# A change to a kernel

A Trainium2 kernel in Tile for eight cores. Each change is traced through the code before it is run; then its result is given, and at the end why.

## The inputs

From the reference program:

~~~python
kernel_name = 'mk_adaln_d1_jaxref_r4_3e8f2e'
~~~

The reference program's inputs, by name, type and shape, before any split over the cores:

~~~text
L0_attn_x: bfloat16 [4, 512, 512]
L0_attn_Wxproj: bfloat16 [257, 512]
L0_attn_Winproj: bfloat16 [128, 512]
L0_attn_Woutproj: bfloat16 [512, 128]
L0_attn_conv_w: bfloat16 [512, 1, 4]
L0_attn_conv_b: bfloat16 [512]
L0_attn_A_log: bfloat16 [128]
L0_attn_D: bfloat16 [512]
L0_ffn_w_router: bfloat16 [2, 512]
L0_ffn_w_fc: bfloat16 [2, 2048, 512]
L0_ffn_w_proj: bfloat16 [2, 512, 2048]
L0_c: bfloat16 [4, 512]
L0_wmod: bfloat16 [512, 3072]
~~~

## The kernel

This version passes the check below.

~~~python
import numpy as np
import concourse.bass as bass
import concourse.tile as tile
from concourse import mybir
from concourse.kernels.custom_comms.mesh import tile_mesh_alltoall_device
from concourse.libnrt import PhysicalAddress, get_dma_mask_from_physical
F32 = mybir.dt.float32
BF16 = mybir.dt.bfloat16
F16 = mybir.dt.float16
I32 = mybir.dt.int32
AF = mybir.ActivationFunctionType
ALU = mybir.AluOpType
ET = mybir.EngineType
L, D, S, H = 512, 512, 128, 2048
T = 256
DT = D // 128
HT = H // 128
BLK = 32
NS = 256 + BLK
XB = 128 - BLK
EPS = 1e-5
HM_SCALE = 1.0 / 64
PIECES = ((0, 1, 0, 256), (1, 2, 0, 256), (0, 1, 256, 512), (1, 2, 256, 512))
def input_shard_spec():
    b = ("core_a", "core_b")
    return {"L0_attn_x": (b, None, None), "L0_wmod": (None, b + ("hbm",))}
def kernel(tc, ins, outs):
    nc = tc.nc
    out = outs[0]
    g = lambda n: ins["L0_" + n]
    x, cvec, wmod = g("attn_x"), g("c"), g("wmod")
    Wx, Win, Wout = g("attn_Wxproj"), g("attn_Winproj"), g("attn_Woutproj")
    conv_w, conv_b, A_log, Dv = g("attn_conv_w"), g("attn_conv_b"), g("attn_A_log"), g("attn_D")
    w_r, w_fc, w_pj = g("ffn_w_router"), g("ffn_w_fc"), g("ffn_w_proj")
    V, A, G, P, SP = nc.vector, nc.scalar, nc.gpsimd, nc.tensor, nc.sync
    with (
        tc.sbuf_pool(name="sb", bufs=1) as sb,
        tc.sbuf_pool(name="wk", bufs=3) as wk,
        tc.psum_pool(name="ps", bufs=8) as ps,
    ):
        def psum(shape, dt=F32, name="ps"):
            return ps.tile(shape, dt, tag="bank", name=name)
        def st(shape, dt, name):
            return sb.tile(shape, dt, name=name)
        res = [st([128, j1 - j0, hi - lo], BF16, f"res{i}") for i, (j0, j1, lo, hi) in enumerate(PIECES)]
        every = [st([128, 8, j1 - j0, hi - lo], BF16, f"every{i}") for i, (j0, j1, lo, hi) in enumerate(PIECES)]
        with tc.manual_schedule(), nc.allow_non_contiguous_dma(reason="tiny vectors"):
            A.preload_act_table_set("natural_log_exp_and_others")
            ct = st([16, 128], BF16, "ct")
            SP.dma_start(out=ct[:], in_=cvec.rearrange("b (k p) -> (b k) p", p=128))
            cw = st([128, DT, 4], BF16, "cw")
            G.dma_start(out=cw[:], in_=conv_w[:, 0, :].rearrange("(k p) t -> p k t", p=128))
            wsh = st([128, DT, 384], BF16, "wsh")
            A.dma_start(out=wsh[:], in_=wmod.rearrange("(k p) n -> p k n", p=128))
            pid = SP.partition_id()
            half = pid % 2
            xq = st([3, D], BF16, "xq")
            SP.dma_start(out=xq[:], in_=x[0][bass.ds(half * (T - 3), 3), :])
            xo = st([128, 2, D], BF16, "xo")
            SP.dma_start(out=xo[:], in_=x[0].rearrange("(n p) d -> p n d", p=128)[:, bass.ds(half * 2, 2), :])
            winn = st([128, D], BF16, "winn")
            SP.dma_start(out=winn[:], in_=Win[:, :])
            wo = st([128, DT, S], BF16, "wo")
            SP.dma_start(out=wo[:], in_=Wout.rearrange("(k p) s -> p k s", p=128))
            rows = [st([n, 128], BF16, f"rows{n}") for n in (12, 9)]
            ROWS = ((0, 0, 4, Wx[2 * S].rearrange("(k p) -> k p", p=128)),
                    (0, 4, 12, w_r.rearrange("e (k p) -> (e k) p", p=128)),
                    (1, 0, 4, conv_b.rearrange("(k p) -> k p", p=128)),
                    (1, 4, 8, Dv.rearrange("(k p) -> k p", p=128)),
                    (1, 8, 9, A_log.rearrange("(o p) -> o p", o=1)))
            vecs = [st([128, n], F32, f"vecs{n}") for n in (12, 9)]
            wd, wrc = vecs[0][:, 0:4], vecs[0][:, 4:12].rearrange("p (e k) -> p e k", e=2)
            cbf, dv, al = vecs[1][:, 0:4], vecs[1][:, 4:8], vecs[1][:, 8:9]
            def row_load(i):
                t, lo, hi, src = ROWS[i]
                SP.dma_start(out=rows[t][lo:hi, :], in_=src)
            def to_vecs(t):
                n = rows[t].shape[0]
                pt = psum([128, 12], BF16, "pvec")
                P.transpose(pt[:, 0:n], rows[t][:], idb[0:n, 0:n])
                return lambda: V.tensor_copy(vecs[t][:], pt[:, 0:n])
            row_load(0)
            row_load(1)
            wfn = st([128, 4, D], BF16, "wfn")
            SP.dma_start(out=wfn[:], in_=w_fc[0, 0:512, :].rearrange("(n p) d -> p n d", p=128))
            tb = np.zeros((8, 128, 9), np.float32)
            for r in range(8):
                tb[r, :, 8] = r % 2
                if r % 2 == 0:
                    tb[r, :, r + 1] = 1
            tbl = nc.inline_tensor(tb)
            who = st([128, 1, 9], F32, "who")
            SP.dma_start(out=who[:], in_=tbl[bass.ds(pid, 1), :, :].rearrange("a p o -> p a o"))
            flag = who[:, 0, 8:9]
            for i in range(2, 5):
                row_load(i)
            wfT = st([128, 2, DT, H], BF16, "wfT")
            wpT = [st([128, 2, HT, 256], BF16, f"wpT{c}") for c in range(2)]
            wxT = st([128, DT, 2 * S], BF16, "wxT")
            winT = st([128, DT, S], BF16, "winT")
            def wf_load(e, lo, hi):
                SP.dma_start_transpose(out=wfT[:, e, :, lo:hi], in_=w_fc[e, lo:hi, :])
            def wpc(e, ht, lo, hi):
                return wpT[lo // 256][:, e, ht, lo % 256:(hi - 1) % 256 + 1]
            def wp_load(e, lo, hi):
                SP.dma_start_transpose(out=wpT[lo // 256][:, e, :, lo % 256:(hi - 1) % 256 + 1], in_=w_pj[e, lo:hi, :])
            silu_e = st([16, 128], F32, "silu_e")
            A.activation(silu_e[:], ct[:], AF.Exp, scale=-1.0)
            A.activation(silu_e[:], silu_e[:], AF.Ln, bias=1.0)
            A.activation(silu_e[:], silu_e[:], AF.Exp, scale=-1.0)
            warm = st([128, 512], BF16, "warm")
            V.memset(warm[:], 0.25)
            iota = st([128, 2, NS], F16, "iota")
            for j in range(2):
                for c0, c1, s0 in ((0, 128, 0), (128, 256, 128 + BLK), (256, NS, 128)):
                    G.iota(iota[:, j, c0:c1], pattern=[[1, c1 - c0]], base=s0 - 128 * j,
                           channel_multiplier=-1, allow_small_or_imprecise_dtypes=True)
            tok = st([128, 2], F32, "tok")
            G.iota(tok[:], pattern=[[128, 2]], base=0, channel_multiplier=1, allow_small_or_imprecise_dtypes=True)
            nst = st([128, 2], F32, "nst")
            G.iota(nst[:], pattern=[[-128, 2]], base=NS, channel_multiplier=-1, allow_small_or_imprecise_dtypes=True)
            ones_h = st([128, 128], F16, "ones_h")
            G.memset(ones_h[:], 1.0)
            eps_t = st([128, 1], F32, "eps_t")
            G.memset(eps_t[:], EPS)
            ones_f = st([128, 128], F32, "ones_f")
            G.memset(ones_f[:], 1.0)
            mones = st([128, 128], F16, "mones")
            G.memset(mones[:], -1.0)
            zero = st([128, T], F32, "zero")
            G.memset(zero[:], 0.0)
            perm = st([128, 2, 384], BF16, "perm")
            G.memset(perm[:, :, NS:], 0.0)
            yt = [st([128, 2, 128], BF16, f"yt{c}") for c in range(2)]
            for c in range(2):
                G.memset(yt[c][:, :, BLK:], 0.0)
            R = st([128, DT, 4], F16, "R")
            G.memset(R[:, :, 2], 1.0)
            G.memset(R[:, :, 3], 0.0)
            id16 = st([128, 128], F16, "id16")
            V.tensor_scalar(id16[:], iota[:, 0, 0:128], 0.0, None, ALU.is_equal)
            idb = st([128, 128], BF16, "idb")
            V.tensor_copy(idb[:], id16[:])
            po = [psum([128, D], F32, f"po{j}") for j in range(2)]
            small = psum([128, 32], F32, "small")
            warm_b = psum([128, 512], F32, "warm_b")
            def warmup(n, pt=warm_b):
                for i in range(n):
                    P.matmul(pt[:], warm[:, 0:128], warm[:], start=True, stop=True, skip_group_check=True)
            warmup(7)
            sc = st([128, 4, DT], F16, "sc")
            scr = st([16, 128], F16, "scr")
            msend = st([128, 8, 3], F32, "msend")
            mod = st([128, 8, 3], F32, "mod")
            modc = mod[:].rearrange("p r m -> p (r m)")
            sa_, ca_, ga_, sb_, cb_, gb_ = [modc[:, 4 * i:4 * i + 4] for i in range(6)]
            dk = [st([128, 4, 128], F16, f"dk{d}") for d in range(DT)]
            def taps(d, eng=V, ks=range(4)):
                for k in ks:
                    eng.tensor_scalar(dk[d][:, k, :], id16[:], cwf[:, d, k:k + 1], None, ALU.mult)
            cwf = st([128, DT, 4], F32, "cwf")
            A.copy(cwf[:], cw[:])
            def taps_a(d, ks):
                for k in ks:
                    A.activation(dk[d][:, k, :], id16[:], AF.Copy, scale=cwf[:, d, k:k + 1])
            taps_a(0, range(4))
            taps_a(2, (0, 1))
            tri = st([128, 2, 128], F16, "tri")
            trc = st([128, 128], F16, "trc")
            V.tensor_scalar(trc[:], iota[:, 0, 0:128], 0.0, -1.0, ALU.is_ge, ALU.mult)
            def tri_j(j):
                V.tensor_scalar(tri[:, j, :], id16[:], nst[:, j:j + 1], None, ALU.mult)
                V.tensor_add(tri[:, j, :], tri[:, j, :], trc[:])
            tri_j(0)
            V.tensor_mul(scr[:], silu_e[:], ct[:])
            pt16 = psum([128, 16], F16, "tpc")
            P.transpose(pt16[:], scr[:], id16[0:16, 0:16])
            tri_j(1)
            st6 = st([128, 3, 6], F32, "st6")
            mvq = st([3, 2], F32, "mvq")
            V.bn_stats(st6[0:3, 2, :], xq[:])
            V.tensor_copy(sc[:].rearrange("p b k -> p (b k)"), pt16[:])
            V.bn_aggr(mvq[:], st6[0:3, 2, :])
            warmup(1)
            pm = psum([128, 3, 4], F32, "pm")
            for m in range(3):
                for k in range(DT):
                    P.matmul(pm[:, m, :], wsh[:, k, m * 128:(m + 1) * 128], sc[:, :, k], start=k == 0, stop=k == DT - 1)
            xT = st([128, DT, T], BF16, "xT")
            ptx = psum([128, DT, T], BF16, "ptx")
            for d in range(DT):
                for j in range(2):
                    P.transpose(ptx[:, d, j * 128:(j + 1) * 128], xo[:, j, d * 128:(d + 1) * 128], idb[:])
            vec0 = to_vecs(0)
            pwin = psum([128, DT, S], BF16, "pwin")
            for d in range(DT):
                P.transpose(pwin[:, d, :], winn[:, d * 128:(d + 1) * 128], idb[:])
            for j in range(2):
                P.matmul(po[j][:], idb[:], xo[:, j, :], start=True, stop=False, skip_group_check=True)
            warmup(1)
            V.bn_stats(st6[:, 0, :], xo[:, 0, :])
            for h in range(2):
                V.tensor_copy(msend[:, h::2, :], pm[:].rearrange("p m b -> p b m"))
            tile_mesh_alltoall_device(tc, mod[:], msend[:], replica_groups=[list(range(8))])
            SP.dma_start_transpose(out=wxT[:], in_=Wx[0:2 * S, :])
            wf_load(0, 512, 1536)
            n16 = st([128, 2, D], F16, "n16")
            nq = st([3, D], F16, "nq")
            mv1 = st([128, 2, 2], F32, "mv1")
            rs1 = st([128, 2], F32, "rs1")
            rsq = st([3, 1], F32, "rsq")
            V.bn_aggr(mv1[:, 0, :], st6[:, 0, :])
            V.bn_stats(st6[:, 1, :], xo[:, 1, :])
            V.bn_aggr(mv1[:, 1, :], st6[:, 1, :])
            vec0()
            def rstd(o, var, n=128):
                A.activation(o, var, AF.Ln, bias=eps_t[0:n, :])
                A.activation(o, o, AF.Exp, scale=-0.5)
            rstd(rs1[:, 0:1], mv1[:, 0, 1:2])
            rstd(rsq[:], mvq[:, 1:2], 3)
            rstd(rs1[:, 1:2], mv1[:, 1, 1:2])
            A.copy(winT[:], pwin[:])
            taps_a(2, (2, 3))
            V.tensor_scalar(n16[:, 0, :], xo[:, 0, :], mv1[:, 0, 0:1], rs1[:, 0:1], ALU.subtract, ALU.mult)
            V.tensor_scalar(nq[:], xq[:], mvq[:, 0:1], rsq[:], ALU.subtract, ALU.mult)
            ca1 = st([128, 4], F32, "ca1")
            V.tensor_scalar(ca1[:], ca_, 1.0, None, ALU.add)
            V.tensor_scalar(n16[:, 1, :], xo[:, 1, :], mv1[:, 1, 0:1], rs1[:, 1:2], ALU.subtract, ALU.mult)
            taps(3, G, (0, 1))
            wdr = st([128, DT, 128], BF16, "wdr")
            G.tensor_copy(wdr[:], wd.unsqueeze(2).to_broadcast([128, DT, 128]))
            taps(3, G, (2, 3))
            ptt = [psum([128, 2, T], F16, f"tp{i}") for i in range(2)]
            for j in range(2):
                for d in range(DT):
                    P.transpose(ptt[d % 2][:, d // 2, j * 128:(j + 1) * 128], n16[:, j, d * 128:(d + 1) * 128], id16[:])
            ptq = psum([128, DT, 4], F16, "tpq")
            for d in range(DT):
                P.transpose(ptq[:, d, 0:3], nq[:, d * 128:(d + 1) * 128], id16[0:3, 0:3])
            caf = st([128, 4], F32, "caf")
            V.tensor_scalar(caf[:], ca_, 1.0, flag, ALU.add, ALU.mult)
            saf = st([128, 4], F32, "saf")
            V.tensor_scalar(saf[:], sa_, flag, None, ALU.mult)
            hTa = st([128, DT, T + 4], F16, "hT")
            for d in range(DT):
                o, i = hTa[:, d, 3:3 + T], ptt[d % 2][:, d // 2, :]
                if d % 2 == 0:
                    V.tensor_scalar(o, i, ca1[:, d:d + 1], sa_[:, d:d + 1], ALU.mult, ALU.add)
                else:
                    A.activation(o, i, AF.Identity, scale=ca1[:, d:d + 1], bias=sa_[:, d:d + 1])
            taps_a(1, (0,))
            hq = st([128, DT, 3], F32, "hq")
            V.tensor_mul(hq[:], ptq[:, :, 0:3], caf[:].unsqueeze(2).to_broadcast([128, DT, 3]))
            V.tensor_add(hTa[:, :, 0:3], hq[:], saf[:].unsqueeze(2).to_broadcast([128, DT, 3]))
            wdc = st([128, DT], F32, "wdc")
            G.tensor_sub(wdc[:], wrc[:, 1, :], wrc[:, 0, :])
            sb1 = st([128, 8], F32, "sb1")
            G.tensor_copy(sb1[:, 0:4], sb_)
            G.tensor_scalar(sb1[:, 4:8], cb_, 1.0, None, ALU.add)
            wrj = st([128, 2, DT], F32, "wrj")
            G.tensor_mul(wrj[:, 0, :], sb1[:, 4:8], wdc[:])
            G.tensor_mul(wrj[:, 1, :], sb1[:, 0:4], wdc[:])
            taps(1, G, (1,))
            sp_ = st([128, 2], F32, "sp_")
            V.tensor_reduce(sp_[:], wrj[:], mybir.AxisListType.X, ALU.add)
            gsrc = modc.rearrange("p (x y) -> p x y", y=12)[:, :, 8:12]
            g2 = st([128, 2, 4], F32, "g2")
            gab = st([128, 2, 4], F32, "gab")
            gtmp = st([128, 2, 4], F32, "gtmp")
            V.tensor_scalar(g2[:], gsrc, 2.0, None, ALU.mult)
            V.tensor_scalar(gab[:], gsrc, 0.0, 0.5, ALU.is_ge, ALU.subtract)
            V.scalar_tensor_tensor(gtmp[:], g2[:], -1.0, g2[:], ALU.mult, ALU.max)
            V.scalar_tensor_tensor(gab[:], gtmp[:], 0.5, gab[:], ALU.max, ALU.mult)
            ga, gcl = gab[:, 0, :], gab[:, 1, :]
            to_vecs(1)()
            taps(1, V, (2, 3))
            gas = st([128, DT], F32, "gas")
            G.tensor_scalar(gas[:], ga, 1.0 / HM_SCALE, None, ALU.mult)
            dg = st([128, DT], F32, "dg")
            G.tensor_mul(dg[:], ga, dv)
            wog = st([128, DT, S], F16, "wog")
            def wog_d(eng, d):
                eng.tensor_scalar(wog[:, d, :], wo[:, d, :], gas[:, d:d + 1], None, ALU.mult)
            wog_d(G, 0)
            wog_d(G, 1)
            xc = [st([128, T], F16, f"xc{d}") for d in range(DT)]
            pd = psum([128, T], F32, "pd")
            for d in range(DT):
                P.matmul(pd[:], wdr[:, d, :], hTa[:, d, 3:T + 3], start=d == 0, stop=d == DT - 1)
            pS = small[:, 0:2]
            P.matmul(pS, ones_f[:], sp_[:], start=True, stop=True, skip_group_check=True)
            u = st([128, T], F32, "u")
            A.activation(u[:], pd[:], AF.Abs)
            A.activation(u[:], u[:], AF.Exp, scale=-1.0)
            A.activation(u[:], u[:], AF.Ln, bias=1.0)
            a_neg = st([128, 1], F32, "a_neg")
            A.activation(a_neg[:], al, AF.Exp)
            def conv(d):
                pt = psum([128, T], F32, "conv")
                for k in range(4):
                    P.matmul(pt[:], dk[d][:, k, :], hTa[:, d, k:k + T], start=k == 0, stop=k == 3)
                if d == 3:
                    A.activation(xc[d][:], pt[:], AF.Identity, bias=cbf[:, d:d + 1])
                else:
                    V.tensor_scalar(xc[d][:], pt[:], cbf[:, d:d + 1], None, ALU.add)
            def proj(pt, w, i):
                for d in (0, 2, 3, 1):
                    P.matmul(pt[:], w[:, d, :], i(d), start=d == 0, stop=d == 1)
            own = lambda d: hTa[:, d, 3:T + 3]
            delta = st([128, T], F32, "delta")
            dA = st([128, T], F32, "dA")
            conv(0)
            S01 = st([128, 2], F32, "S01")
            V.tensor_copy(S01[:], pS)
            S0m = st([128, 1], F32, "S0m")
            V.tensor_scalar(S0m[:], S01[:, 0:1], -1.0 / D, None, ALU.mult)
            conv(2)
            wrp = st([128, DT], F32, "wrp")
            G.tensor_scalar(wrp[:], wrj[:, 0, :], S0m[:], None, ALU.add)
            G.tensor_copy(R[:, :, 0], wrp[:])
            G.tensor_sub(R[:, :, 1], wrp[:], R[:, :, 0])
            RD32 = st([128, DT, 2], F32, "RD32")
            RD = st([128, DT, 4], F16, "RD")
            G.tensor_mul(RD32[:, :, 0], wrp[:], dg[:])
            G.tensor_copy(RD32[:, :, 1], dg[:])
            G.tensor_copy(RD[:, :, 0::2], RD32[:])
            G.tensor_sub(RD[:, :, 1::2], RD32[:], RD[:, :, 0::2])
            V.scalar_tensor_tensor(delta[:], pd[:], 0.0, u[:], ALU.max, ALU.add)
            conv(3)
            conv(1)
            V.tensor_scalar(a_neg[:], a_neg[:], -1.0, None, ALU.mult)
            wog_d(V, 2)
            wog_d(V, 3)
            A.activation(dA[:], delta[:], AF.Exp, scale=a_neg[:])
            wpn = st([128, H], BF16, "wpn")
            A.dma_start(out=wpn[:, 0:H // 2], in_=w_pj[0, 0:128, 0:H // 2])
            A.copy(xT[:], ptx[:])
            A.dma_start(out=wpn[:, H // 2:], in_=w_pj[0, 0:128, H // 2:])
            dD = st([128, DT, 128], F16, "dD")
            for d in range(2):
                G.tensor_scalar(dD[:, d, :], id16[:], dg[:, d:d + 1], None, ALU.mult)
            bup = st([128, T], F32, "bup")
            bu = st([128, T], F32, "bu")
            hs = st([128, T], F32, "hs")
            pB = psum([128, T], F32, "pB")
            proj(pB, wxT[:, :, 0:S], own)
            V.tensor_mul(bup[:], delta[:], pB[:])
            px = psum([128, T], F32, "px")
            proj(px, winT[:], lambda d: xc[d][:])
            V.tensor_mul(bu[:], px[:], bup[:])
            V.tensor_tensor_scan(hs[:], dA[:], bu[:], 0.0, ALU.mult, ALU.add)
            hsend = st([128, 8, 1], F32, "hsend")
            hrecv = st([128, 8, 1], F32, "hrecv")
            V.tensor_scalar(hsend[:, :, 0], who[:, 0, 0:8], hs[:, T - 1:T], None, ALU.mult)
            tile_mesh_alltoall_device(tc, hrecv[:], hsend[:], replica_groups=[list(range(8))])
            wf_load(0, 1536, 2048)
            wf_load(1, 0, 1024)
            wf_load(1, 1024, 2048)
            for p in ((0, 128, 256), (1, 0, 256), (0, 256, 512), (1, 256, 384), (1, 384, 512)):
                wp_load(*p)
            pC = psum([128, T], F32, "pC")
            proj(pC, wxT[:, :, S:2 * S], own)
            cum = st([128, T], F32, "cum")
            V.tensor_tensor_scan(cum[:], dA[:], zero[:], 1.0, ALU.mult, ALU.add)
            for d in range(2, DT):
                V.tensor_scalar(dD[:, d, :], id16[:], dg[:, d:d + 1], None, ALU.mult)
            cs = st([128, T], F32, "cs")
            A.activation(cs[:], pC[:], AF.Copy, scale=HM_SCALE)
            hml = st([128, T], F32, "hml")
            cm = st([128, T], F32, "cm")
            G.tensor_mul(hml[:], cs[:], hs[:])
            G.tensor_mul(cm[:], cs[:], cum[:])
            S0n = st([128, 3], F32, "S0n")
            A.activation(S0n[:, 2:3], S01[:, 1:2], AF.Abs)
            G.tensor_mul(S0n[:, 0:1], S01[:, 1:2], S0n[:, 2:3])
            G.tensor_scalar(S0n[:, 1:2], S0n[:, 0:1], EPS, None, ALU.mult)
            G.tensor_scalar(S0n[:, 0:1], S0n[:, 0:1], -1.0, None, ALU.mult)
            pv = small[:, 4:8]
            for d in range(DT):
                P.matmul(pv, wog[:, d, :], R[:, d, :], start=d == 0, stop=d == DT - 1, skip_group_check=True)
            v0 = st([128, 4], F32, "v0")
            A.copy(v0[:], pv)
            v32 = st([128, 2], F32, "v32")
            V.tensor_add(v32[:], v0[:, 0::2], v0[:, 1::2])
            vv = st([128, 4], F16, "vv")
            V.tensor_copy(vv[:, 0::2], v32[:])
            V.tensor_sub(vv[:, 1::2], v32[:], vv[:, 0::2])
            def wf_group(d):
                pt = psum([128, 512], BF16, "tpwf")
                for n in range(4):
                    P.transpose(pt[:, n * 128:(n + 1) * 128], wfn[:, n, d * 128:(d + 1) * 128], idb[:])
                return lambda: A.copy(wfT[:, 0, d, 0:512], pt[:])
            def wp_group(i):
                pt = psum([128, 8, 128], BF16, "tpwp")
                for n in range(8):
                    P.transpose(pt[:, n, :], wpn[:, (i * 8 + n) * 128:(i * 8 + n + 1) * 128], idb[:])
                return lambda: A.copy(wpT[0][:, 0, i * 8:i * 8 + 8, 0:128], pt[:])
            pw = psum([128, D], F16, "tpw")
            for d in range(DT):
                P.transpose(pw[:, d * 128:(d + 1) * 128], wog[:, d, :], id16[:])
            woT = st([128, D], F16, "woT")
            A.copy(woT[:], pw[:])
            wf_group(0)()
            wf_group(1)()
            qa = small[:, 8:16].rearrange("p (j q) -> p j q", j=2)
            qm = small[:, 16:20].rearrange("p (j q) -> p j q", j=2)
            for j in range(2):
                for d in range(DT):
                    P.matmul(qa[:, j, :], xT[:, d, j * 128:(j + 1) * 128], R[:, d, :], start=d + j == 0, stop=False,
                             skip_group_check=True)
                for d in range(DT):
                    P.matmul(qa[:, j, :], xc[d][:, j * 128:(j + 1) * 128], RD[:, d, :], start=False, stop=d == DT - 1,
                             skip_group_check=True)
            qc = st([128, 2, 4], F32, "qc")
            q0 = st([128, 2, 2], F32, "q0")
            qs = st([128, 2, 2], F32, "qs")
            wf_group(2)()
            for j in range(2):
                for d in range(DT):
                    P.matmul(po[j][:, d * 128:(d + 1) * 128], xc[d][:, j * 128:(j + 1) * 128], dD[:, d, :],
                             start=False, stop=False, skip_group_check=True)
            wf_group(3)()
            gb_rep = st([128, DT, 128], F16, "gb_rep")
            A.copy(gb_rep[:], gcl.unsqueeze(2).to_broadcast([128, DT, 128]))
            wpa = wp_group(0)
            V.tensor_copy(qc[:], qa)
            V.tensor_add(q0[:], qc[:, :, 0::2], qc[:, :, 1::2])
            h0 = st([128, 1], F32, "h0")
            V.tensor_reduce(h0[:], hrecv[:, :, 0], mybir.AxisListType.X, ALU.add)
            hm = st([128, T], F16, "hm")
            for j in range(2):
                V.scalar_tensor_tensor(hm[:, j * 128:(j + 1) * 128], cm[:, j * 128:(j + 1) * 128], h0[:],
                                       hml[:, j * 128:(j + 1) * 128], ALU.mult, ALU.add)
            for j in range(2):
                for k in range(2):
                    P.matmul(qm[:, j, :], hm[:, j * 128:(j + 1) * 128], vv[:, k::2], start=j + k == 0, stop=k == 1,
                             skip_group_check=True)
            for j in range(2):
                P.matmul(po[j][:], hm[:, j * 128:(j + 1) * 128], woT[:], start=False, stop=True, skip_group_check=True)
            gbr = st([128, D], F32, "gbr")
            prow = psum([128, 512], F32, "row_gb")
            warmup(3, prow)
            for d in range(DT):
                P.matmul(prow[:, d * 128:(d + 1) * 128], gb_rep[:, d, :], id16[:], start=True, stop=True, skip_group_check=True)
            wpb = wp_group(1)
            junk = st([128, D], F32, "junk")
            ssq = st([128, 1], F32, "ssq")
            vr = st([128, 3], F32, "vr")
            st2 = st([128, 6], F32, "st2")
            sm = st([128, 2], F32, "sm")
            mm = st([128, 1], F32, "mm")
            za = st([128, 2], F32, "za")
            zz = st([128, 2], F32, "zz")
            n2 = st([128, 2, D], BF16, "n2")
            zq = qs[:, :, 0]
            V.tensor_add(qs[:], qm, q0[:])
            V.tensor_scalar(sm[:], qs[:, :, 1], -1.0 / D, None, ALU.mult)
            V.scalar_tensor_tensor(za[:], zq, -1.0, zq, ALU.mult, ALU.max)
            V.bn_stats(st2[:], po[0][:])
            A.activation(junk[:], po[1][:], AF.Square, accum_out=ssq[:])
            A.activation(n2[:, 0, :], po[0][:], AF.Identity, bias=sm[:, 0:1])
            A.copy(gbr[:], prow[:])
            V.tensor_mul(mm[:], sm[:, 1:2], sm[:, 1:2])
            V.tensor_mul(zz[:], za[:], zq)
            V.bn_aggr(vr[:, 0:2], st2[:])
            V.tensor_scalar(zz[:], zz[:], S0n[:, 1:2], None, ALU.add)
            V.scalar_tensor_tensor(vr[:, 2:3], ssq[:], 1.0 / D, mm[:], ALU.mult, ALU.subtract)
            e1 = st([128, 2], F16, "e1")
            V.scalar_tensor_tensor(e1[:], vr[:, 1:3], S0n[:, 0:1], zz[:], ALU.mult, ALU.is_lt)
            rsb = st([128, 2], BF16, "rsb")
            rsf = st([128, 2], F32, "rsf")
            rs2 = st([128, 2], F32, "rs2")
            A.activation(rs2[:], vr[:, 1:3], AF.Ln, bias=eps_t[:])
            A.activation(rs2[:], rs2[:], AF.Exp, scale=-0.5)
            V.tensor_scalar(n2[:, 1, :], po[1][:], sm[:, 1:2], None, ALU.add)
            pr = small[:, 20:23]
            P.matmul(pr[:, 0:1], tri[:, 0, :], e1[:, 0:1], start=True, stop=True, skip_group_check=True)
            P.matmul(pr[:, 1:2], mones[:], e1[:, 0:1], start=True, stop=False, skip_group_check=True)
            P.matmul(pr[:, 1:2], tri[:, 1, :], e1[:, 1:2], start=False, stop=True, skip_group_check=True)
            P.matmul(pr[:, 2:3], ones_h[:], e1[:, 0:1], start=True, stop=False, skip_group_check=True)
            P.matmul(pr[:, 2:3], ones_h[:], e1[:, 1:2], start=False, stop=True, skip_group_check=True)
            pos = pr
            wpa()
            for j in range(2):
                V.tensor_scalar(perm[:, j, 0:NS], iota[:, j, :], pos[:, j:j + 1], rs2[:, j:j + 1], ALU.is_equal, ALU.mult)
            eo_i = st([128, 1], I32, "eo_i")
            h2T = st([128, DT, NS], BF16, "h2T")
            permT = st([128, 3, T], BF16, "permT")
            parts = ((0, 128), (128, NS))
            gb = [[psum([128, 2, hi - lo], F32, f"gat{lo}{i}") for i in range(2)] for lo, hi in parts]
            for b, (lo, hi) in enumerate(parts):
                for j in range(2):
                    for d in range(DT):
                        P.matmul(gb[b][d // 2][:, d % 2, :], n2[:, j, d * 128:(d + 1) * 128], perm[:, j, lo:hi],
                                 start=j == 0 and d % 2 == 0, stop=j == 1, skip_group_check=True)
                for d in (0, 2, 1, 3):
                    o, i = h2T[:, d, lo:hi], gb[b][d // 2][:, d % 2, :]
                    if d >= 2:
                        V.tensor_scalar(o, i, sb1[:, 4 + d:5 + d], sb1[:, d:d + 1], ALU.mult, ALU.add)
                    else:
                        A.activation(o, i, AF.Identity, scale=sb1[:, 4 + d:5 + d], bias=sb1[:, d:d + 1])
            ptp3 = psum([128, 3, T], BF16, "tpp")
            for j in range(2):
                for b, c0 in enumerate((0, 128, 256)):
                    P.transpose(ptp3[:, b, j * 128:(j + 1) * 128], perm[:, j, c0:c0 + 128], idb[:])
            A.copy(permT[:], ptp3[:])
            wpb()
            V.tensor_scalar(eo_i[:], pos[:, 2:3], 128.5, None, ALU.is_gt)
            posc = st([128, 2], F32, "posc")
            V.tensor_copy(posc[:], pos[:, 0:2])
            nd = st([128, 1], F32, "nd")
            V.tensor_scalar(nd[:], pos[:, 2:3], 128.0, None, ALU.subtract)
            V.tensor_mul(nd[:], nd[:], nd[:])
            ext_i = st([128, 1], I32, "ext_i")
            V.tensor_scalar(ext_i[:], nd[:], BLK * BLK + 0.5, None, ALU.is_gt)
            z = st([128, 2], F32, "z")
            V.tensor_copy(rsb[:], rs2[:])
            V.tensor_copy(rsf[:], rsb[:])
            V.tensor_mul(z[:], zq, rs2[:])
            x1 = st([128, 2, D], F32, "x1")
            A.copy(x1[:, 0, :], po[0][:])
            V.tensor_copy(x1[:, 1, :], po[1][:])
            pw_ = st([128, 2], F32, "pw_")
            A.activation(pw_[:], z[:], AF.Abs, bias=S01[:, 1:2])
            A.activation(pw_[:], pw_[:], AF.Exp, scale=-1.0)
            V.tensor_scalar_add(pw_[:], pw_[:], 1.0)
            V.tensor_mul(pw_[:], pw_[:], rsf[:])
            V.reciprocal(pw_[:], pw_[:])
            COL = ((0, 128), (128, 128), (256, BLK))
            aT = [st([128, HT, w], BF16, f"aT{b}") for b, (_, w) in enumerate(COL)]
            def of_e(a):
                return a.rearrange("p o n -> p (o n)")
            def fc(pt, e, h, w, hts):
                for i, ht in enumerate(hts):
                    for d in range(DT):
                        P.matmul(pt[:, i * w:(i + 1) * w], wfT[:, e, d, ht * 128:(ht + 1) * 128], h(d),
                                 start=d == 0, stop=d == DT - 1)
            pend = []
            def act_end():
                if pend:
                    V.tensor_mul(*pend.pop())
            def act(pt, out):
                n = pt.shape[0]
                hb = wk.tile([128, 512], BF16, name="hb")[0:n, :]
                mx = wk.tile([128, 512], BF16, name="mx")[0:n, :]
                A.copy(hb, pt)
                V.tensor_scalar(mx, hb, 0.25, None, ALU.mult)
                act_end()
                V.tensor_max(mx, mx, hb)
                pend.append((out, mx, hb))
            def chosen(fn):
                with tc.If(eo > 0) as cmp:
                    fn(1)
                with cmp.Else():
                    fn(0)
            def flat(a):
                return a.rearrange("p h t -> p (h t)")
            hcol = lambda b: (lambda d: h2T[:, d, COL[b][0]:COL[b][0] + COL[b][1]])
            for e in range(2):
                for h4 in range(HT // 4):
                    pt = psum([128, 512], F32, "fc")
                    fc(pt, e, hcol(e), 128, range(h4 * 4, h4 * 4 + 4))
                    act(pt[:], flat(aT[e][:, h4 * 4:(h4 + 1) * 4, :]))
            eo = P.value_load(eo_i[0:1, 0:1], min_val=0, max_val=1)
            pts = psum([128, 512], F32, "fc")
            chosen(lambda e: fc(pts, e, hcol(2), BLK, range(HT)))
            act(pts[:], flat(aT[2][:]))
            act_end()
            CS = ((0, 256), (256, 384), (384, 512))
            ys = [[st([128, hi - lo], BF16, f"ys{c}{e}") for e in range(2)] for c, (lo, hi) in enumerate(CS)]
            yo = st([128, D], BF16, "yo")
            def proj_e(c, e, mid=None):
                lo, hi = CS[c]
                pt = psum([128, hi - lo], F32, "pj")
                for ht in range(HT):
                    if mid and ht == HT // 2:
                        mid()
                    P.matmul(pt[:], aT[e][:, ht, :], wpc(e, ht, lo, hi), start=ht == 0, stop=ht == HT - 1)
                V.tensor_mul(ys[c][e][:], pt[:], gbr[:, lo:hi])
            def proj_o(c):
                pt = psum([128, 2, BLK], F32, "pj")
                def part(e):
                    for k in range(2):
                        for ht in range(HT):
                            P.matmul(pt[:, k, :], wpT[c][:, e, ht, k * 128:(k + 1) * 128], aT[2][:, ht, :],
                                     start=ht == 0, stop=ht == HT - 1, skip_group_check=True)
                chosen(part)
                V.tensor_mul(yt[c][:, :, 0:BLK], pt[:], gcl[:, 2 * c:2 * c + 2].unsqueeze(2).to_broadcast([128, 2, BLK]))
                def back():
                    py = psum([128, 256], BF16, "tpo")
                    for k in range(2):
                        P.transpose(py[:, k * 128:(k + 1) * 128], yt[c][:, k, :], idb[:])
                    A.copy(yo[:, c * 256:(c + 1) * 256], py[:])
                return back
            def fin(pts, c, blks, first, last):
                lo, hi = CS[c]
                for j in range(2):
                    for blk in blks:
                        y = yo[:, lo:hi] if blk == 2 else ys[c][blk][:]
                        P.matmul(pts[j][:], permT[:, blk, j * 128:(j + 1) * 128], y, start=blk == first, stop=blk == last)
            def fin_out(pts, c):
                lo, hi = CS[c]
                for j in range(2):
                    r = res[lo // 256 * 2 + j][:, 0, lo % 256:(hi - 1) % 256 + 1]
                    V.scalar_tensor_tensor(r, pts[j][:], pw_[:, j:j + 1], x1[:, j, lo:hi], ALU.mult, ALU.add)
            proj_e(0, 0)
            proj_e(0, 1)
            back = proj_o(0)
            proj_e(1, 0)
            back()
            pb = st([128, 2], F32, "pb")
            aX = st([128, HT, XB], BF16, "aX")
            pTX = st([XB, T], BF16, "pTX")
            yX = st([XB, D], BF16, "yX")
            def corr_x(lo, hi, pt):
                py = pt[0:XB, 0:hi - lo]
                for ht in range(HT):
                    P.matmul(py, aX[:, ht, :], of_e(wpT[lo // 256][:, bass.ds(eo, 1), ht, :]), start=ht == 0,
                             stop=ht == HT - 1)
                V.tensor_mul(yX[:, lo:hi], py, gbr[0:XB, lo:hi])
            def add_x(lo, hi, pts):
                for j in range(2):
                    pt = pts[j][:, 0:hi - lo]
                    P.matmul(pt, pTX[:, j * 128:(j + 1) * 128], yX[:, lo:hi], start=True, stop=True)
                    V.scalar_tensor_tensor(x1[:, j, lo:hi], pt, pb[:, j:j + 1], x1[:, j, lo:hi], ALU.mult, ALU.add)
            ext = nc.values_load(ext_i[0:1, 0:1], engines=[ET.PE, ET.Activation, ET.DVE], min_val=0, max_val=1)
            with tc.If(ext > 0):
                xs = st([128, 2], F32, "xs")
                xa = st([128, 2], F32, "xa")
                xe = st([128, 2], F32, "xe")
                bad = st([128, 2], F32, "bad")
                V.tensor_add(xa[:], posc[:], tok[:])
                V.tensor_scalar(xs[:], xa[:], -2.0, NS - 1.0, ALU.mult, ALU.add)
                V.tensor_copy(xe[:], e1[:])
                V.tensor_mul(xs[:], xs[:], xe[:])
                V.tensor_add(xs[:], xs[:], xa[:])
                V.tensor_scalar(xs[:], xs[:], 128.0 + BLK, None, ALU.subtract)
                V.tensor_scalar(bad[:], xs[:], 0.0, None, ALU.is_ge)
                V.tensor_scalar(xs[:], xs[:], tok[:, 0:1], None, ALU.subtract)
                permX = st([128, 2, XB], BF16, "permX")
                for j in range(2):
                    V.tensor_scalar(permX[:, j, :], iota[:, 0, 0:XB], xs[:, j:j + 1], rsf[:, j:j + 1], ALU.is_equal, ALU.mult)
                hX = st([128, DT, XB], BF16, "hX")
                ptg_x = psum([128, 512], F32, "gatX")
                for d in range(DT):
                    pt = ptg_x[:, d * XB:(d + 1) * XB]
                    for j in range(2):
                        P.matmul(pt, n2[:, j, d * 128:(d + 1) * 128], permX[:, j, :], start=j == 0, stop=j == 1)
                    V.tensor_scalar(hX[:, d, :], pt, sb1[:, 4 + d:5 + d], sb1[:, d:d + 1], ALU.mult, ALU.add)
                aXt = st([XB, H], BF16, "aXt")
                ptf_x = [psum([128, 512], F32, "fcX") for _ in range(2)]
                ptp = psum([128, 1024], BF16, "tpX")
                for i in range(4):
                    pt = ptf_x[i % 2][0:XB, :]
                    for d in range(DT):
                        P.matmul(pt, hX[:, d, :], of_e(wfT[:, bass.ds(eo, 1), d, i * 512:(i + 1) * 512]), start=d == 0,
                                 stop=d == DT - 1)
                    act(pt, aXt[:, i * 512:(i + 1) * 512])
                    act_end()
                for i in range(2):
                    for ht in range(8):
                        P.transpose(ptp[:, ht * XB:(ht + 1) * XB], aXt[:, (i * 8 + ht) * 128:(i * 8 + ht + 1) * 128],
                                    idb[0:XB, 0:XB])
                    V.tensor_copy(flat(aX[:, i * 8:(i + 1) * 8, :]), ptp[:, 0:8 * XB])
                for j in range(2):
                    P.transpose(ptp[0:XB, j * 128:(j + 1) * 128], permX[:, j, :], idb[:])
                V.tensor_copy(pTX[:], ptp[0:XB, 0:T])
                corr_x(0, 256, ptf_x[0])
                V.tensor_mul(pb[:], pw_[:], bad[:])
                add_x(0, 256, (ptf_x[1], ptg_x))
                V.tensor_sub(pw_[:], pw_[:], pb[:])
            f0 = [psum([128, 256], F32, "fin") for j in range(2)]
            fin(f0, 0, (0, 1, 2), 0, 2)
            fin_out(f0, 0)
            proj_e(2, 0)
            proj_e(1, 1)
            with tc.If(ext > 0):
                ptx2 = [psum([128, 256], F32, "finX") for j in range(2)]
                corr_x(256, 512, ptx2[0])
                add_x(256, 512, (ptx2[1], ptx2[0]))
            back = proj_o(1)
            f1 = [psum([128, 128], F32, "fin") for j in range(2)]
            f2 = [psum([128, 128], F32, "fin") for j in range(2)]
            proj_e(2, 1, back)
            fin(f1, 1, (0, 1, 2), 0, 2)
            fin_out(f1, 1)
            fin(f2, 2, (0, 2), 0, 1)
            fin(f2, 2, (1,), 0, 1)
            fin_out(f2, 2)
        outv = out.rearrange("b (h j p) d -> p (b h) j d", h=2, j=2)
        with tc.collective(replica_groups=[list(range(8))], shared_outs=[e[:] for e in every], sems=len(PIECES)) as cc:
            recv = list(cc.sems)
            for arm in tc.SwitchCoreId([ET.Pool, ET.SP], n=128):
                rank = arm.logical % 8
                if rank == 0:
                    tot = 0
                    for r in range(1, 8):
                        tot += bin(_mask(arm, r, 0)).count("1")
                    cc.wait_entry_barrier(synchronizes=[e[:] for e in every])
                    for i, (j0, j1, lo, hi) in enumerate(PIECES):
                        nc.gpsimd.dma_start(out=outv[:, 0, j0:j1, lo:hi], in_=res[i][:])
                        cc.wait_inc(recv[i], tot, acquire=[every[i][:]])
                        nc.sync.dma_start(out=outv[:, 1:8, j0:j1, lo:hi], in_=every[i][:, 1:8])
                else:
                    pa = _core(arm, 0)
                    for i in range(len(PIECES)):
                        cc.remote_dma(every[i][:, rank], res[i][:], remote_sem=recv[i], pid=pa.pnc, routing_id=pa.rid,
                                      dma_engine_mask=_mask(arm, rank, 0))
def _core(arm, r):
    from concourse.libnrt import logical_to_physical_core_id
    lg = arm.logical - arm.logical % 8 + r
    return PhysicalAddress.from_phys(logical_to_physical_core_id(lg), node_id=arm.pa.node_id)
def _mask(arm, src, dst):
    return get_dma_mask_from_physical(_core(arm, src).phys, _core(arm, dst).phys)
~~~

## The check

Each version is built for the chip and then run in the instruction-level simulator with its race detector on. The run must end, and the outputs must be finite and agree with the reference within bounds. A version can fail by a data race, a semaphore race, a deadlock, NaN or inf, wrong values, a read of memory that it has not written, or a refusal by the build. The simulator fills memory that was never written with NaN and refuses most reads of bytes that still belong to an earlier tile. Tile gives a tile its slot at its first write; tiles of one tag take their slots in the order in which the code first writes them, while other ready work may be reordered; a deadlock over slots is found when the kernel is built. The race detector takes semaphore waits and drains, with what follows from them, as order. Queue order serves between TensorE's matmuls and transposes, except in the row-tile case below; on another engine it does not order a compute instruction's write after an earlier compute instruction's read, whatever the distance. It also counts as data races, when nothing orders them, two engines on one PSUM bank and 32-partition quadrant, reads included; two matmuls from different row tiles of one tiling mode into one bank and quadrant; and two Pool instructions in which different Q7 cores both read or both write the same 16 partitions, the cores being counted from each operand's start partition. A wait on an engine's compute instruction covers its earlier compute instructions. Most reads of SBUF or PSUM bytes last written under another tensor's name are refused, padding included.

## Change 1, to the kernel above

~~~diff
--- before.py
+++ after.py
@@ -261,8 +261,6 @@
             G.tensor_mul(wrj[:, 0, :], sb1[:, 4:8], wdc[:])
             G.tensor_mul(wrj[:, 1, :], sb1[:, 0:4], wdc[:])
             taps(1, G, (1,))
-            sp_ = st([128, 2], F32, "sp_")
-            V.tensor_reduce(sp_[:], wrj[:], mybir.AxisListType.X, ALU.add)
             gsrc = modc.rearrange("p (x y) -> p x y", y=12)[:, :, 8:12]
             g2 = st([128, 2, 4], F32, "g2")
             gab = st([128, 2, 4], F32, "gab")
@@ -272,6 +270,8 @@
             V.scalar_tensor_tensor(gtmp[:], g2[:], -1.0, g2[:], ALU.mult, ALU.max)
             V.scalar_tensor_tensor(gab[:], gtmp[:], 0.5, gab[:], ALU.max, ALU.mult)
             ga, gcl = gab[:, 0, :], gab[:, 1, :]
+            sp_ = st([128, 2], F32, "sp_")
+            V.tensor_reduce(sp_[:], wrj[:], mybir.AxisListType.X, ALU.add)
             to_vecs(1)()
             taps(1, V, (2, 3))
             gas = st([128, DT], F32, "gas")
@@ -285,20 +285,12 @@
             wog_d(G, 1)
             xc = [st([128, T], F16, f"xc{d}") for d in range(DT)]
             pd = psum([128, T], F32, "pd")
-            for d in range(DT):
-                P.matmul(pd[:], wdr[:, d, :], hTa[:, d, 3:T + 3], start=d == 0, stop=d == DT - 1)
-            pS = small[:, 0:2]
-            P.matmul(pS, ones_f[:], sp_[:], start=True, stop=True, skip_group_check=True)
-            u = st([128, T], F32, "u")
-            A.activation(u[:], pd[:], AF.Abs)
-            A.activation(u[:], u[:], AF.Exp, scale=-1.0)
-            A.activation(u[:], u[:], AF.Ln, bias=1.0)
-            a_neg = st([128, 1], F32, "a_neg")
-            A.activation(a_neg[:], al, AF.Exp)
-            def conv(d):
+            def conv(d, mid=None):
                 pt = psum([128, T], F32, "conv")
-                for k in range(4):
-                    P.matmul(pt[:], dk[d][:, k, :], hTa[:, d, k:k + T], start=k == 0, stop=k == 3)
+                for k in (3, 0, 1, 2):
+                    P.matmul(pt[:], dk[d][:, k, :], hTa[:, d, k:k + T], start=k == 3, stop=k == 2)
+                if mid:
+                    mid()
                 if d == 3:
                     A.activation(xc[d][:], pt[:], AF.Identity, bias=cbf[:, d:d + 1])
                 else:
@@ -309,11 +301,23 @@
             own = lambda d: hTa[:, d, 3:T + 3]
             delta = st([128, T], F32, "delta")
             dA = st([128, T], F32, "dA")
-            conv(0)
+            def step(ds):
+                for d in ds:
+                    P.matmul(pd[:], wdr[:, d, :], hTa[:, d, 3:T + 3], start=d == 0, stop=d == 3)
+            step((0, 2, 1))
+            conv(0, lambda: step((3,)))
+            u = st([128, T], F32, "u")
+            A.activation(u[:], pd[:], AF.Abs)
+            A.activation(u[:], u[:], AF.Exp, scale=-1.0)
+            A.activation(u[:], u[:], AF.Ln, bias=1.0)
+            pS = small[:, 0:2]
+            P.matmul(pS, ones_f[:], sp_[:], start=True, stop=True, skip_group_check=True)
             S01 = st([128, 2], F32, "S01")
             V.tensor_copy(S01[:], pS)
             S0m = st([128, 1], F32, "S0m")
             V.tensor_scalar(S0m[:], S01[:, 0:1], -1.0 / D, None, ALU.mult)
+            a_neg = st([128, 1], F32, "a_neg")
+            A.activation(a_neg[:], al, AF.Exp)
             conv(2)
             wrp = st([128, DT], F32, "wrp")
             G.tensor_scalar(wrp[:], wrj[:, 0, :], S0m[:], None, ALU.add)
@@ -361,15 +365,11 @@
             pC = psum([128, T], F32, "pC")
             proj(pC, wxT[:, :, S:2 * S], own)
             cum = st([128, T], F32, "cum")
-            V.tensor_tensor_scan(cum[:], dA[:], zero[:], 1.0, ALU.mult, ALU.add)
-            for d in range(2, DT):
-                V.tensor_scalar(dD[:, d, :], id16[:], dg[:, d:d + 1], None, ALU.mult)
             cs = st([128, T], F32, "cs")
             A.activation(cs[:], pC[:], AF.Copy, scale=HM_SCALE)
             hml = st([128, T], F32, "hml")
             cm = st([128, T], F32, "cm")
             G.tensor_mul(hml[:], cs[:], hs[:])
-            G.tensor_mul(cm[:], cs[:], cum[:])
             S0n = st([128, 3], F32, "S0n")
             A.activation(S0n[:, 2:3], S01[:, 1:2], AF.Abs)
             G.tensor_mul(S0n[:, 0:1], S01[:, 1:2], S0n[:, 2:3])
@@ -380,11 +380,6 @@
                 P.matmul(pv, wog[:, d, :], R[:, d, :], start=d == 0, stop=d == DT - 1, skip_group_check=True)
             v0 = st([128, 4], F32, "v0")
             A.copy(v0[:], pv)
-            v32 = st([128, 2], F32, "v32")
-            V.tensor_add(v32[:], v0[:, 0::2], v0[:, 1::2])
-            vv = st([128, 4], F16, "vv")
-            V.tensor_copy(vv[:, 0::2], v32[:])
-            V.tensor_sub(vv[:, 1::2], v32[:], vv[:, 0::2])
             def wf_group(d):
                 pt = psum([128, 512], BF16, "tpwf")
                 for n in range(4):
@@ -415,6 +410,13 @@
             q0 = st([128, 2, 2], F32, "q0")
             qs = st([128, 2, 2], F32, "qs")
             wf_group(2)()
+            v32 = st([128, 2], F32, "v32")
+            V.tensor_add(v32[:], v0[:, 0::2], v0[:, 1::2])
+            V.tensor_tensor_scan(cum[:], dA[:], zero[:], 1.0, ALU.mult, ALU.add)
+            vv = st([128, 4], F16, "vv")
+            V.tensor_copy(vv[:, 0::2], v32[:])
+            for d in range(2, DT):
+                V.tensor_scalar(dD[:, d, :], id16[:], dg[:, d:d + 1], None, ALU.mult)
             for j in range(2):
                 for d in range(DT):
                     P.matmul(po[j][:, d * 128:(d + 1) * 128], xc[d][:, j * 128:(j + 1) * 128], dD[:, d, :],
@@ -423,7 +425,9 @@
             gb_rep = st([128, DT, 128], F16, "gb_rep")
             A.copy(gb_rep[:], gcl.unsqueeze(2).to_broadcast([128, DT, 128]))
             wpa = wp_group(0)
+            V.tensor_sub(vv[:, 1::2], v32[:], vv[:, 0::2])
             V.tensor_copy(qc[:], qa)
+            V.tensor_mul(cm[:], cs[:], cum[:])
             V.tensor_add(q0[:], qc[:, :, 0::2], qc[:, :, 1::2])
             h0 = st([128, 1], F32, "h0")
             V.tensor_reduce(h0[:], hrecv[:, :, 0], mybir.AxisListType.X, ALU.add)
@@ -431,12 +435,14 @@
             for j in range(2):
                 V.scalar_tensor_tensor(hm[:, j * 128:(j + 1) * 128], cm[:, j * 128:(j + 1) * 128], h0[:],
                                        hml[:, j * 128:(j + 1) * 128], ALU.mult, ALU.add)
+            def po_hm(j):
+                P.matmul(po[j][:], hm[:, j * 128:(j + 1) * 128], woT[:], start=False, stop=True, skip_group_check=True)
+            po_hm(0)
             for j in range(2):
                 for k in range(2):
                     P.matmul(qm[:, j, :], hm[:, j * 128:(j + 1) * 128], vv[:, k::2], start=j + k == 0, stop=k == 1,
                              skip_group_check=True)
-            for j in range(2):
-                P.matmul(po[j][:], hm[:, j * 128:(j + 1) * 128], woT[:], start=False, stop=True, skip_group_check=True)
+            po_hm(1)
             gbr = st([128, D], F32, "gbr")
             prow = psum([128, 512], F32, "row_gb")
             warmup(3, prow)
@@ -453,17 +459,16 @@
             zz = st([128, 2], F32, "zz")
             n2 = st([128, 2, D], BF16, "n2")
             zq = qs[:, :, 0]
+            V.bn_stats(st2[:], po[0][:])
             V.tensor_add(qs[:], qm, q0[:])
             V.tensor_scalar(sm[:], qs[:, :, 1], -1.0 / D, None, ALU.mult)
             V.scalar_tensor_tensor(za[:], zq, -1.0, zq, ALU.mult, ALU.max)
-            V.bn_stats(st2[:], po[0][:])
+            V.bn_aggr(vr[:, 0:2], st2[:])
             A.activation(junk[:], po[1][:], AF.Square, accum_out=ssq[:])
             A.activation(n2[:, 0, :], po[0][:], AF.Identity, bias=sm[:, 0:1])
-            A.copy(gbr[:], prow[:])
-            V.tensor_mul(mm[:], sm[:, 1:2], sm[:, 1:2])
-            V.tensor_mul(zz[:], za[:], zq)
-            V.bn_aggr(vr[:, 0:2], st2[:])
-            V.tensor_scalar(zz[:], zz[:], S0n[:, 1:2], None, ALU.add)
+            G.tensor_mul(mm[:], sm[:, 1:2], sm[:, 1:2])
+            G.tensor_mul(zz[:], za[:], zq)
+            G.tensor_scalar(zz[:], zz[:], S0n[:, 1:2], None, ALU.add)
             V.scalar_tensor_tensor(vr[:, 2:3], ssq[:], 1.0 / D, mm[:], ALU.mult, ALU.subtract)
             e1 = st([128, 2], F16, "e1")
             V.scalar_tensor_tensor(e1[:], vr[:, 1:3], S0n[:, 0:1], zz[:], ALU.mult, ALU.is_lt)
@@ -480,6 +485,7 @@
             P.matmul(pr[:, 2:3], ones_h[:], e1[:, 0:1], start=True, stop=False, skip_group_check=True)
             P.matmul(pr[:, 2:3], ones_h[:], e1[:, 1:2], start=False, stop=True, skip_group_check=True)
             pos = pr
+            A.copy(gbr[:], prow[:])
             wpa()
             for j in range(2):
                 V.tensor_scalar(perm[:, j, 0:NS], iota[:, j, :], pos[:, j:j + 1], rs2[:, j:j + 1], ALU.is_equal, ALU.mult)
~~~

### Trace

1. Hunks in the diff's order.
 - `sp_`: its allocation and reduce move below the `gab` chain. SBUF `sp_`, `wrj`.
 - The `pd` loop, the `pS` matmul, the `u` chain and `a_neg` leave their place. `conv` gains `mid` and tap order (3, 0, 1, 2). PSUM tag "bank".
 - `step` appears: `step((0, 2, 1))`, then `conv(0, lambda: step((3,)))`, then `u`, `pS`, `S01`, `S0m`, `a_neg`.
 - The `cum` scan, `dD` for d = 2, 3 and `cm` leave the block after `pC`. `v32` and `vv` leave the block after `v0`.
 - After `wf_group(2)()` come `v32`, `cum`, `vv[:, 0::2]` and `dD` 2, 3. After `wp_group(0)` come the `vv` subtraction and `cm`, the latter now on V.
 - `po_hm(0)` goes before the `qm` matmuls and `po_hm(1)` after.
 - `bn_stats` and `bn_aggr` move earlier; `mm` and `zz` go to G.
 - `A.copy(gbr[:], prow[:])` moves below the `pr` matmuls.

2. `sp_`. The writer is `V.tensor_reduce(sp_[:], wrj[:], ...)`, and the only reader is the `pS` matmul, still later. `wrj` is written by the two G multiplies above and not rewritten. Shape [128, 2] from [128, 2, 4] is unchanged. Closed.

3. `pd` accumulation. Does the new order keep one start and one stop? `step((0, 2, 1))` issues d=0 with start true, then d=2 and d=1 with both flags false. `conv(0)` issues four matmuls, and `mid()` issues d=3 with start false and stop true. So the terms are 0, 2, 1, 3, each once. Does the conv start inside the open `pd` group erase its bits? The Trainium skill's PSUM page says a `first_mm` matmul clears only the 2 KiB bank holding its output, in the quadrants it writes. `pd` and `conv` are separate tiles of tag "bank", each padded to one bank, and both are live, so they cannot share one. The group survives.

4. Conv taps. For k=3 the start is true and columns 3..258 are read; then 0..255, 1..256, and k=2 reads 2..257 with stop true. `hTa` has 260 columns. The halo columns 0..2 are written by `V.tensor_add(hTa[:, :, 0:3], ...)` before. All four convs use the same closed sequence. `dk[0]` and `dk[2]` come from `taps_a`; `dk[3]` and `dk[1]` come from G, A and V, all earlier in the code. Evacuation follows `mid()`, but it reads `pt`, not `pd`. Closed.

5. First readers of `pd`. `A.activation(u[:], pd[:], AF.Abs)` is written after `conv(0, ...)` and therefore after d=3. `V.scalar_tensor_tensor(delta[:], pd[:], 0.0, u[:], ...)` is later still. Both read the full group.

6. Slots of tag "bank", 8 in all. First writes were `pd`, `small`, `conv0`; now they are `pd`, `conv0`, `small`, `conv2`, `conv3`, `conv1`. Could a request wait on a later instruction? Around `conv(0)` the held tiles are `po0`, `po1`, `ptx` and `pd`; the `tp0`, `tp1`, `tpq` and `pvec` tiles are released by V and A instructions already in the code before it. With `small`, five are held, leaving three for convs. `conv1` is the fourth and takes a slot freed by `conv0`, whose V evacuation stands before `S01` and needs only P work already issued. `delta`, which frees `pd`, sits before `conv(3)` on V and needs only A's `u`, whose inputs precede it. No cycle.

7. `small`. Its first write is still the `pS` matmul with start. `V.tensor_copy(S01[:], pS)` follows it; `S0m` follows, then `wrp` on G. `pv`, `qa`, `qm` and `pr` keep their order. `qm`'s start clears bits of the bank, but `qa` was finished by its stop and data stays. `V.tensor_copy(qc[:], qa)` against the following `qm` writes to that bank is ordered by Tile's bank tracking. Closed.

8. `a_neg`. A writes the exponential of `al`, with `vecs[1]` filled by `to_vecs(1)()`; V negates it after `conv(1)`; `dA` reads it after that. Order kept.

9. Late `cum`, `dD`, `vv`, `cm`. `cum` is written after `wf_group(2)()` and read by `V.tensor_mul(cm[:], cs[:], cum[:])` later. `cm` is read by the `hm` loop, after it. `dD[:, 2]` and `dD[:, 3]` are written just before the `po` matmuls that read d = 2, 3; d = 0, 1 came from G long before. `vv[:, 0::2]` precedes the subtraction, and both precede the `qm` matmuls. `v32` needs `v0`, written by A earlier. `dA` and `zero` have no later writer. The operands of `cm` on V are fp32 SBUF tiles starting at partition 0. Every byte is written before its first read.

10. `po` split. `po_hm(0)` closes `po[0]` with start false and stop true; both `po` groups began with the `idb` matmul and took the `dD` terms before. The `qm` matmuls between touch `small` only. Does `hm[:, 0:128]` exist? The V loop over j writes both halves above. `bn_stats` on `po[0]` and A's read of `po[0]` for `n2[:, 0, :]` share a bank, and two engines reading it would be a race. The Trainium skill's PSUM page counts two reads as a collision too, so an order is needed; Tile serialises same-bank pairs of two engines within a tensor, and A's read also needs `sm`, which V writes after `bn_stats`. Ordered.

11. `mm` and `zz` on G. Is a PSUM operand involved? `sm`, `za`, `qs`, `S0n` are all `st` tiles in SBUF, fp32; `zq` is `qs[:, :, 0]`, not `qm`. So the Pool restriction is met. Each operand starts at partition 0 on 128 partitions, so each core touches its own 16 and no two cores overlap. `zz` is updated in place on G; the dependency between the two Pool instructions is tracked by Tile, and the cores agree. V then reads `mm` in `vr[:, 2:3]` and `zz` in `e1`, across engines with a wait. G waits on V's `sm` and `za`, which precede V's waits on G. No cycle.

12. `vr`. `bn_aggr` writes columns 0:2 and the later V instruction column 2; the `e1` and `rs2` reads of 1:3 come after both. `st2` is written by `bn_stats` first. Closed.

13. `prow` held longer. At the gather the held tiles are `po0`, `po1`, `small`, `wpa`'s tile, `prow` and `wpb`'s tile: six. The four `gat` tiles need two more than are free. They come from `A.copy(gbr[:], prow[:])` and `wpa()`, both on A before the gather evacuations. The A work in front of them needs `vr`, `po` and P matmuls already issued, never a `gat` matmul. `ptp3` then takes a slot of `gb[0]`, whose evacuations precede `permT`. First reads of `gbr` are in `proj_e`, far later. No cycle.

14. Weighing. Arithmetic is the same up to summation order in fp32, and the router's terms keep their formula. The riskiest new access is the `pd` group left open across `conv(0)`; it closes on `step((3,))` with stop, before `A.activation(u[:], pd[:], AF.Abs)`, in a bank of its own. The next is the longer hold of `prow`, closed by the A order in step 13. No fault was found; the forecast is a pass.

Verdict before the run: it passes the check (chance of passing: 90 in 100).

### Result

The version passed the check.

## Why change 1 passed

A near version read memory that it had not written, or went out of bounds:

~~~text
concourse.bass_interp.WorkerFailure: Worker process crashed during simulation: 1 (exit code 1), 2 (exit code 1), 3 (exit code 1), 4 (exit code 1), 5 (exit code 1), 6 (exit code 1), 7 (exit code 1), 8 (exit code 1)
Worker 1 raised RuntimeError: Attempt to read data for sbuf tensor dD_429 (id: 97) accessed memory that's uninitialized
(The other workers' errors are in this exception's `raised`, and on stderr.)
~~~

From that version to this one:

~~~diff
--- before.py
+++ after.py
@@ -411,4 +411,11 @@
             qs = st([128, 2, 2], F32, "qs")
             wf_group(2)()
+            v32 = st([128, 2], F32, "v32")
+            V.tensor_add(v32[:], v0[:, 0::2], v0[:, 1::2])
+            V.tensor_tensor_scan(cum[:], dA[:], zero[:], 1.0, ALU.mult, ALU.add)
+            vv = st([128, 4], F16, "vv")
+            V.tensor_copy(vv[:, 0::2], v32[:])
+            for d in range(2, DT):
+                V.tensor_scalar(dD[:, d, :], id16[:], dg[:, d:d + 1], None, ALU.mult)
             for j in range(2):
                 for d in range(DT):
@@ -419,11 +426,4 @@
             A.copy(gb_rep[:], gcl.unsqueeze(2).to_broadcast([128, DT, 128]))
             wpa = wp_group(0)
-            v32 = st([128, 2], F32, "v32")
-            V.tensor_add(v32[:], v0[:, 0::2], v0[:, 1::2])
-            V.tensor_tensor_scan(cum[:], dA[:], zero[:], 1.0, ALU.mult, ALU.add)
-            vv = st([128, 4], F16, "vv")
-            V.tensor_copy(vv[:, 0::2], v32[:])
-            for d in range(2, DT):
-                V.tensor_scalar(dD[:, d, :], id16[:], dg[:, d:d + 1], None, ALU.mult)
             V.tensor_sub(vv[:, 1::2], v32[:], vv[:, 0::2])
             V.tensor_copy(qc[:], qa)
~~~

The easiest place to break was the postponed second half of `dD`. The change takes `V.tensor_scalar(dD[:, d, :], id16[:], dg[:, d:d + 1], None, ALU.mult)` for d = 2, 3 out of the block after `pC` and writes it much later, on V. Its readers are the `po[j][:, d * 128:(d + 1) * 128]` matmuls, which take `dD[:, d, :]` for all four d.

In this version the loop `for d in range(2, DT):` stands after `wf_group(2)()` and directly before those matmuls, so Tile, which records dependencies as the code is traced, makes each matmul for d = 2 and 3 wait for the V write.

In the near version the same seven lines stood after `wpa = wp_group(0)`, below the matmuls. The matmuls for d = 2 and 3 then came first in program order, with no earlier writer to wait for; G had filled only d = 0 and 1. The message names that tensor: `sbuf tensor dD_429` "accessed memory that's uninitialized". The deciding rule comes from the message and the code: a first write must precede its first read in the traced order.

The other moved values also precede their readers: `cum` before `cm`, both halves of `vv` before the `qm` matmuls, and the d=3 `pd` matmul before `AF.Abs`.

On a chip. No chip run of this version is shown, and a pass in the simulator leaves that open.

The trace in hindsight. The forecast was right. Step 9 decided it: it placed the `dD` writes "just before the `po` matmuls that read d = 2, 3", which is exactly the order whose reversal failed in the near version.

Step 13 holds too, down to its detail: "`ptp3` then takes a slot of `gb[0]`". Its own count holds six tiles, and the copies of `prow` and `wpa()` free two; with four `gat` tiles all eight slots are full, but `wpb()` comes only after `ptp3`, so a `gat` tile must free one. On A and on V alike the evacuations of `gb[0]` are written before those of `gb[1]`, so the first `gat` tile to be freed is one of `gb[0]`; the no-cycle finding stands.

The build settles the doubts over slots; the run settles those over the open `pd` group and the Pool instructions, in the simulator only.

To carry over. When a write that fills part of a tensor is postponed in a Tile kernel, find the first instruction that reads that part, looping over every index, and check that the write still stands above it in the code.
